# A change to a kernel

A Trainium2 kernel in Tile for eight cores. Each change is traced through the code before it is run; then its result is given, and at the end why.

## The inputs

From the reference program:

~~~python
kernel_name = 'mk_xattn_ffn_d1_seqx_r2_e8ff2b'
~~~

The reference program's inputs, by name, type and shape, before any split over the cores:

~~~text
x: bfloat16 [2, 2048, 512]
ctx_768: bfloat16 [2, 77, 384]
L0_xattn_Wq: bfloat16 [512, 1024]
L0_xattn_Wk: bfloat16 [384, 1024]
L0_xattn_Wv: bfloat16 [384, 1024]
L0_xattn_Wout: bfloat16 [1024, 512]
L0_xattn_bout: bfloat16 [512]
L0_ffn_W_r: bfloat16 [512, 512]
L0_ffn_W_k: bfloat16 [512, 512]
L0_ffn_W_v: bfloat16 [512, 512]
L0_ffn_mu_r: bfloat16 [512]
L0_ffn_mu_k: bfloat16 [512]
~~~

## The kernel

This version passes the check below.

~~~python
import concourse.bass as bass
from concourse import mybir
from concourse.libnrt import (
    CoreAddress,
    get_dma_mask_from_physical,
    logical_to_physical_core_id,
)
from concourse.masks import make_identity
BF = mybir.dt.bfloat16
F32 = mybir.dt.float32
ACT = mybir.ActivationFunctionType
ALU = mybir.AluOpType
AX = mybir.AxisListType
ET = mybir.EngineType
N_CORES = 8
HEADS = 8
KEYS = 154
TAIL = KEYS - 128
D = 512
NT = 4
SCALE = 1.5 * 128 ** -0.5
def input_shard_spec():
    cores = ("core_a", "core_b", "hbm")
    return {
        "x": ("core_a", ("core_b", "hbm"), None),
        "L0_xattn_Wk": (None, cores),
        "L0_xattn_Wv": (None, cores),
        "L0_xattn_Wout": (cores, None),
        "L0_ffn_W_r": (("core_a", "core_b"), "hbm"),
        "L0_ffn_W_k": (("core_a", "core_b"), "hbm"),
        "L0_ffn_W_v": (("core_a", "core_b"), "hbm"),
    }
def route(arm, src, dst):
    base = arm.logical - arm.logical % N_CORES
    s = logical_to_physical_core_id(base + src, 0)
    d = logical_to_physical_core_id(base + dst, 0)
    a = CoreAddress.from_physical(d)
    return a.pnc, a.rid, get_dma_mask_from_physical(s, d)
ORDER = """
    stx3:V w12:P:0 w0:P:1 ctx:P:2 stx0:V w10:P:3 pwx3:G w9:P:0 w11:P:1 w8:P:3 ctxc:V w6:P:0 pwx0:G apx3:V
    w7:P:1 k:P:3 ltx3:P:0 apx0:V kc:A w5:P:2 kl_:G lcx3:V w4:P:1 ltx0:P:3 v:P:2 q00:P:1 lcx0:V vc:V bm_:P:0
    qc00:A bt_:P:3 bmc:V q01:P:2 btc:V stx1:V q41:P:1 btd:G qc01:A bl_:G stx2:V s30:P:0 pwx1:G mu:P:0 f:P:3
    mx30:V qc41:A q40:P:2 pwx2:G fc:A apx1:V ex30:A muc:V apx2:V mub:G s00:P:1 qc40:V ltx1:P:1 ltx2:P:0
    lcx1:V w2:P:2 lcx2:V w1:P:2 s31:P:0 mx00:V q02:P:2 mx31:V ex00:A q62:P:1 qc02:V iv30:V n301:V ex31:A
    q22:P:0 n303:V nt30:G qc62:V n302:G iv00:V n300:V n002:V s01:P:1 n000:G n003:V n001:V t30:P:2 qc22:A
    iv31:V mx01:V nt00:G q42:P:1 n313:A n311:G n312:A fc2:A nt31:V tc30:V n310:A s10:P:0 fl_:G qc42:V ex01:A
    t00:P:0 t31:P:3 tc00:V a30:P:2 tc31:V mx10:V s11:P:1 iv01:V n010:V ex10:A n013:G nt01:V a31:P n011:V
    mx11:V n012:G ex11:A t01:P:1 iv10:V x13:V s20:P:0 nt10:G a00:P:0 n100:V sty3:V n103:G n101:G n102:A
    iv11:V tc01:A mx20:V pwy3:G s21:P:1 n111:A t10:P:3 n112:A mx21:V a01:P n110:A nt11:G ex20:A apy3:V
    tc10:V n113:G lty3:P:2 x10:V t11:P:1 lcy3:A a10:P:3 tc11:V ex21:A hc:V iv20:V sty0:V hs:G nt20:G a11:P
    n203:V n202:V pwy0:G n201:A n200:V iv21:V n212:A n210:V nt21:V n213:A n211:V t20:P:0 x11:V t21:P:2
    apy0:A w3:P:1 tc20:V tc21:A lty0:P:1 sty1:V a20:P:3 lcy0:A ht:V md0:V pwy1:G a21:P mm0:V apy1:A mx_0:V
    lty1:P:0 x12:V fk0:P:2 lcy1:A sty2:V fr00:P:1 kr0:A md1:V pwy2:G fr01:P:3 th00:A ks0:V mm1:V th01:A
    fy00:P:0 apy2:A mx_1:V fy01:P:2 lty2:P:1 g00:V fk1:P:3 g01:V ob00:V ob01:V em0:G fr1:P:0 lcy2:V kr1:A
    md2:V md3:G ks1:A mm2:V th1:A fy1:P:2 em1:G mx_2:V mm3:G fk2:P:1 g1:V ob1:V fr2:P:3 kr2:A em2:G ks2:V
    mx_3:V th2:A fy2:P:0 fk3:P:2 g2:V ob2:V fr30:P:1 kr3:A fr31:P:3 em3:G th30:A ks3:V th31:A fy30:P:0
    fy31:P:2 g30:V ob30:V g31:V em4:G ob31:V em5:G
"""
def schedule(ops):
    return [(w.split(":") + [0])[:3] for w in ORDER.split()]
def kernel(tc, ins, outs):
    nc = tc.nc
    out = outs[0]
    x = ins["x"]
    ctx = ins["ctx_768"]
    wq, wk = ins["L0_xattn_Wq"], ins["L0_xattn_Wk"]
    wv, wo = ins["L0_xattn_Wv"], ins["L0_xattn_Wout"]
    bout = ins["L0_xattn_bout"]
    fr, fk, fv = ins["L0_ffn_W_r"], ins["L0_ffn_W_k"], ins["L0_ffn_W_v"]
    mur, muk = ins["L0_ffn_mu_r"], ins["L0_ffn_mu_k"]
    pe, dve, act, pool, sp = nc.tensor, nc.vector, nc.scalar, nc.gpsimd, nc.sync
    groups = [list(range(N_CORES))]
    with (
        tc.sbuf_pool(name="const", bufs=1) as cp,
        tc.psum_pool(name="psum", bufs=1) as pp,
        tc.tile_pool(name="dram", bufs=1, space=bass.MemoryType.DRAM) as dp,
    ):
        kall = cp.tile([128, N_CORES, KEYS], BF, name="kall")
        ball = cp.tile([128, N_CORES, D], BF, name="ball")
        fall = cp.tile([128, N_CORES, 768], BF, name="fall")
        taild = dp.tile([N_CORES, TAIL, D], BF, name="taild")
        halo = cp.tile([128, 4], BF, name="halo")
        recv = cp.tile([128, NT, N_CORES, D], BF, name="recv")
        dve.memset(halo[:], 0.0)
        mhalf = cp.tile([128, 1], F32, name="mhalf")
        dve.memset(mhalf[:], -0.5)
        zeros = cp.tile([128, D], BF, name="zeros")
        dve.memset(zeros[:], 0.0)
        et = cp.tile([128, NT, 2, 128], BF, name="et")
        dve.memset(et[:], 0.0)
        warm = cp.tile([128, 1], F32, name="warm")
        act.activation(warm[:], mhalf[:], ACT.Exp)
        ident = cp.tile([128, 128], BF, name="ident")
        make_identity(nc, ident[:])
        ctx_s = cp.tile([77, 2, 384], BF, name="ctx_s")
        wv_s = cp.tile([128, 3, 128], BF, name="wv_s")
        wo_s = cp.tile([128, D], BF, name="wo_s")
        xs = cp.tile([128, NT, D], BF, name="xs")
        wq_s = cp.tile([128, 4, 1024], BF, name="wq_s")
        wk_s = cp.tile([128, 3, 128], BF, name="wk_s")
        f_s = cp.tile([128, 3, 256], BF, name="f_s")
        mu8 = cp.tile([8, 128], BF, name="mu8")
        bo_s = cp.tile([128, D], BF, name="bo_s")
        xr = x.rearrange("b (t p) c -> p (b t) c", p=128)
        wqr = wq.rearrange("(k p) n -> p k n", p=128)
        sp.dma_start(out=xs[:, 3, :], in_=xr[:, 3, :])
        sp.dma_start(out=ctx_s[:], in_=ctx.rearrange("b m c -> m b c"))
        sp.dma_start(out=xs[:, 0, :], in_=xr[:, 0, :])
        sp.dma_start(out=wk_s[:], in_=wk.rearrange("(k p) n -> p k n", p=128))
        sp.dma_start(out=wq_s[:, :, 0:512], in_=wqr[:, :, 0:512])
        sp.dma_start(out=wv_s[:], in_=wv.rearrange("(k p) n -> p k n", p=128))
        sp.dma_start(out=wo_s[:], in_=wo[:, :])
        sp.dma_start(out=bo_s[:], in_=bout[:].unsqueeze(0).broadcast_to([128, D]))
        sp.dma_start(out=wq_s[:, :, 512:1024], in_=wqr[:, :, 512:1024])
        sp.dma_start(out=xs[:, 1:3, :], in_=xr[:, 1:3, :])
        for m, w in enumerate((fr, fk, fv)):
            sp.dma_start(out=f_s[:, m, :], in_=w[:, :])
        sp.dma_start(out=mu8[0:4, :], in_=mur.rearrange("(k p) -> k p", p=128))
        sp.dma_start(out=mu8[4:8, :], in_=muk.rearrange("(k p) -> k p", p=128))
        bankS = [pp.tile([128, 2, 512], F32, name=f"bs{i}") for i in range(2)]
        bankM = [pp.tile([128, 512], F32, name=f"bm{i}") for i in range(4)]
        slot = {}
        def M(key):
            return bankM[slot[key]]
        def MB(key, n):
            return bankM[slot[key]][:].bitcast(BF)[:, 0:n]
        def S(key):
            return bankS[slot[key]]
        def sb(name, shape, dt=BF):
            return cp.tile(shape, dt, name=name)
        xT = sb("xT", [128, 4, D])
        qT = sb("qT", [128, HEADS, D])
        kT = sb("kT", [128, KEYS])
        ctxT = sb("ctxT", [128, 3, KEYS])
        x1 = sb("x1", [128, NT, D], F32)
        x2T = sb("x2T", [128, 4, 2 + D])
        hsrc = sb("hsrc", [128, 4])
        ob = sb("ob", [128, NT, D])
        btail = sb("btail", [4 * TAIL, 2, D])
        vT = sb("vT", [128, KEYS])
        bmine = sb("bmine", [128, D])
        tails = sb("tails", [TAIL, D])
        fmine = sb("fmine", [128, 768])
        mu = sb("mu", [128, 2, 4, 128])
        muT = sb("muT", [128, 8])
        fr_ = fall[:].rearrange("p (j a) (m c d) -> p m a c j d", a=2, m=3, c=2)
        def wT(m, c):
            return fr_[:, m, c // 2, c % 2]
        ops = []
        fns = {}
        E = {"P": pe, "V": dve, "A": act, "G": pool}
        def op(name, eng, fn, deps="", alloc=None, free="", at=0, lag=0):
            ops.append(dict(
                name=name, eng=eng, deps=deps.split(), at=at, lag=lag,
                alloc=tuple(alloc.split(":")) if alloc else None,
                free=[tuple(f.split(":")) for f in free.split()]))
            fns[name] = fn
        def copy(e, dst, src):
            (act.copy if e is act else e.tensor_copy)(dst, src)
        def mm(n, k=1):
            return {"P": int(k * max(64, n) * 0.52) + 10}
        def ln(key, src, dst, deps, cost, at=0):
            flex = "A" in cost
            nbias = sb(f"nm{key}", [128, 1], F32) if flex else None
            st = sb(f"st{key}", [128, 6], F32)
            mv = sb(f"mv{key}", [128, 2], F32)
            rstd = sb(f"rs{key}", [128, 1], F32)
            xn = sb(f"xn{key}", [128, D])
            def stats(e):
                dve.bn_stats(st[:], src)
                dve.bn_aggr(mv[:], st[:])
            def power(e):
                pool.tensor_scalar(rstd[:], mv[:, 1:2], 1e-5, None, ALU.add)
                pool.tensor_tensor(rstd[:], rstd[:], mhalf[:], ALU.pow)
                if flex:
                    pool.tensor_scalar(nbias[:], mv[:, 0:1], rstd[:], -1.0, ALU.mult, ALU.mult)
            def apply(e):
                if e is act:
                    act.activation(xn[:], src, ACT.Identity, bias=nbias[:], scale=rstd[:])
                else:
                    dve.tensor_scalar(xn[:], src, mv[:, 0:1], rstd[:], ALU.subtract, ALU.mult)
            def turn(e):
                p = MB(f"lt{key}", 512)
                for c in range(4):
                    pe.transpose(p[:, c * 128:(c + 1) * 128], xn[:, c * 128:(c + 1) * 128], ident[:])
            def take(e):
                copy(e, dst, MB(f"lt{key}", 512).rearrange("p (c t) -> p c t", c=4))
            op(f"st{key}", {"V": 805}, stats, deps, at=at)
            op(f"pw{key}", {"G": 1060 if flex else 785}, power, f"st{key}")
            op(f"ap{key}", cost, apply, f"pw{key}")
            op(f"lt{key}", mm(128, 4), turn, f"ap{key}", alloc=f"M:lt{key}")
            op(f"lc{key}", {"A": 478, "V": 331}, take, f"lt{key}", free=f"M:lt{key}")
        AT = dict(x3=2450, ctx=2820, x0=3150, wk=3700, wq0=5300, wv=5850, wo=6250, bo=6600, wq1=8200, x1=9000, x2=9000, f=9600, mu=10200)
        pos = {3: 0, 0: 1, 1: 2, 2: 3}
        for t in (3, 0, 1, 2):
            ln(f"x{t}", xs[:, t, :], xT[:, :, pos[t] * 128:(pos[t] + 1) * 128], "", {"V": 323}, at=AT[f"x{t}"])
        def ctx_t(e):
            p = MB("ctx", 3 * 156).rearrange("p (c k) -> p c k", c=3)
            for c in range(3):
                for b in range(2):
                    pe.transpose(p[:, c, b * 78:b * 78 + 77], ctx_s[:, b, c * 128:(c + 1) * 128], ident[0:77, 0:77])
        def ctx_c(e):
            copy(e, ctxT[:].rearrange("p c (b m) -> p c b m", b=2),
                 MB("ctx", 3 * 156).rearrange("p (c b m) -> p c b m", c=3, b=2)[:, :, :, 0:77])
        op("ctx", mm(77, 6), ctx_t, at=AT["ctx"], alloc="M:ctx")
        op("ctxc", {"V": 305}, ctx_c, "ctx", free="M:ctx")
        def k_mm(e):
            for c in range(3):
                pe.matmul(M("k")[:, 0:KEYS], wk_s[:, c, :], ctxT[:, c, :], start=c == 0, stop=c == 2)
        def k_c(e):
            act.mul(kT[:], M("k")[:, 0:KEYS], SCALE)
        def k_send(e):
            inc = cc.remote_dma_broadcast_einops(kall[:], kT[:], remote_sem=s_k, repeat="R p f -> S p R f")
            cc.wait_inc(s_k, inc, acquire=[kall[:]])
        op("k", mm(154, 3), k_mm, "ctxc", alloc="M:k", at=AT["wk"])
        op("kc", {"A": 180}, k_c, "k", free="M:k")
        op("kl_", {"G": 120}, k_send, "kc")
        op("kl", {"D": 1000}, None, "kl_+250", at=7700, lag=1000)
        def make_q(h, g):
            n, w0, w = ((4, 0, 128), (4, 128, 128), (2, 256, 256))[g]
            def run(e):
                p = M(f"q{h}{g}")
                for i in range(n):
                    for c in range(4):
                        pe.matmul(
                            p[:, i * w:(i + 1) * w], wq_s[:, c, (h + i) * 128:(h + i + 1) * 128],
                            xT[:, c, w0:w0 + w], start=c == 0, stop=c == 3)
            def take(e):
                copy(e, qT[:, h:h + n, w0:w0 + w], M(f"q{h}{g}")[:].rearrange("p (i t) -> p i t", i=n))
            op(f"q{h}{g}", mm(512, 4), run, ("lcx3", "lcx0", "lcx1 lcx2")[g], alloc=f"M:q{h}{g}",
               at=AT["wq0" if h < 4 else "wq1"])
            op(f"qc{h}{g}", {"A": 478, "V": 602}, take, f"q{h}{g}", free=f"M:q{h}{g}")
        for g in range(3):
            for h in range(0, 8, 4 if g < 2 else 2):
                make_q(h, g)
        def softmax(t, half):
            u = f"{t}{half}"
            ts_ = slice(pos[t] * 128, (pos[t] + 1) * 128)
            ex = sb(f"e{u}", [128, 4, KEYS])
            sm = sb(f"sm{u}", [128, 4], F32)
            nb = sb(f"nb{u}", [128, 4], F32)
            rs = sb(f"ri{u}", [128, 4], F32)
            eT = sb(f"eT{u}", [128, 5, 128])
            def scores(e):
                for i in range(4):
                    pe.matmul(
                        S(f"s{u}")[:, i // 2, (i % 2) * KEYS:(i % 2 + 1) * KEYS],
                        qT[:, half * 4 + i, ts_], kall[:, half * 4 + i, :], start=True, stop=True)
            def peak(e):
                dve.tensor_reduce(
                    nb[:].rearrange("p (b h) -> p b h", b=2),
                    S(f"s{u}")[:, :, 0:2 * KEYS].rearrange("p b (h k) -> p b h k", h=2),
                    AX.X, ALU.max, negate=True)
            def expo(e):
                for i in range(4):
                    act.activation(
                        ex[:, i, :], S(f"s{u}")[:, i // 2, (i % 2) * KEYS:(i % 2 + 1) * KEYS],
                        ACT.Exp, bias=nb[:, i:i + 1], accum_out=sm[:, i:i + 1])
            def inv(e):
                dve.reciprocal(rs[:], sm[:])
            def norm_tail(e):
                e.tensor_tensor(
                    et[:, t, half, 0:104].rearrange("p (h k) -> p h k", h=4), ex[:, :, 128:KEYS],
                    rs[:].unsqueeze(2).broadcast_to([128, 4, TAIL]), ALU.mult)
            def norm(i):
                def run(e):
                    v = ex[:, i, 0:128]
                    if e is act:
                        act.activation(v, v, ACT.Copy, scale=rs[:, i:i + 1])
                    else:
                        e.tensor_scalar(v, v, rs[:, i:i + 1], None, ALU.mult)
                return run
            def turn(e):
                p = MB(f"t{u}", 640)
                for i in range(4):
                    pe.transpose(p[:, i * 128:(i + 1) * 128], ex[:, i, 0:128], ident[:])
                pe.transpose(p[:, 512:640], et[:, t, half, :], ident[:])
            def take(e):
                copy(e, eT[:], MB(f"t{u}", 640).rearrange("p (i t) -> p i t", i=5))
            def attend(e):
                o = M(f"o{t}")
                for i in range(4):
                    pe.matmul(o[:], eT[:, i, :], ball[:, half * 4 + i, :], start=half == 0 and i == 0, stop=False)
                pe.matmul(o[:], eT[0:104, 4, :], btail[:, half, :], start=False, stop=half == 1)
            op(f"s{u}", mm(154, 4), scores, "kl " + (f"qc{half * 4}{pos[t]}" if pos[t] < 2 else f"qc{half * 4}2 qc{half * 4 + 2}2"), alloc=f"S:s{u}")
            op(f"mx{u}", {"V": 706}, peak, f"s{u}")
            op(f"ex{u}", {"A": 1464}, expo, f"mx{u}", free=f"S:s{u}")
            op(f"iv{u}", {"V": 95}, inv, f"ex{u}")
            op(f"nt{u}", {"V": 177, "G": 330}, norm_tail, f"iv{u}")
            for i in range(4):
                op(f"n{u}{i}", {"V": 163, "G": 574, "A": 260}, norm(i), f"iv{u}")
            op(f"t{u}", mm(128, 5), turn, f"nt{u} " + " ".join(f"n{u}{i}" for i in range(4)), alloc=f"M:t{u}")
            op(f"tc{u}", {"A": 584, "V": 398}, take, f"t{u}", free=f"M:t{u}")
            op(f"a{u}", mm(512, 5), attend, "bl bt " + (f"tc{u} t{t}1" if half == 0 else f"tc{u} a{t}0"),
               alloc=f"M:o{t}" if half == 0 else None)
        for t in range(NT):
            softmax(t, 0)
            softmax(t, 1)
        def after(t):
            def add(e):
                dve.tensor_tensor(x1[:, t, :], M(f"o{t}")[:], xs[:, t, :], ALU.add)
            op(f"x1{t}", {"V": 602}, add, f"a{t}1", free=f"M:o{t}")
            ln(f"y{t}", x1[:, t, :], x2T[:, :, 2 + t * 128:2 + (t + 1) * 128], f"x1{t}", {"V": 456, "A": 478})
        for t in range(NT):
            after(t)
        def v_mm(e):
            for c in range(3):
                pe.matmul(M("v")[:, 0:KEYS], wv_s[:, c, :], ctxT[:, c, :], start=c == 0, stop=c == 2)
        def v_c(e):
            copy(e, vT[:], M("v")[:, 0:KEYS])
        def b_tail(e):
            pe.matmul(M("bt")[0:TAIL, :], vT[:, 128:KEYS], wo_s[:], start=True, stop=True)
        def b_tail_c(e):
            dve.scalar_tensor_tensor(tails[:], bo_s[0:TAIL, :], 1.0 / HEADS, M("bt")[0:TAIL, :], ALU.mult, ALU.add)
        def b_main(e):
            pe.matmul(M("bm")[:], vT[:, 0:128], wo_s[:], start=True, stop=True)
        def b_main_c(e):
            dve.scalar_tensor_tensor(bmine[:], bo_s[:], 1.0 / HEADS, M("bm")[:], ALU.mult, ALU.add)
        def b_send_tail(e):
            inc = cc.remote_dma_broadcast_einops(taild[:], tails[:], remote_sem=s_t, repeat="R p f -> S R p f")
            cc.wait_inc(s_t, inc, acquire=[taild[:]])
            sp.dma_start(out=btail[:], in_=taild[:].rearrange("(g h) p f -> (h p) g f", g=2))
        def b_send(e):
            inc = cc.remote_dma_broadcast_einops(ball[:], bmine[:], remote_sem=s_b, repeat="R p f -> S p R f")
            cc.wait_inc(s_b, inc, acquire=[ball[:]])
        op("v", mm(154, 3), v_mm, "ctxc", alloc="M:v", at=AT["wv"])
        op("vc", {"V": 225}, v_c, "v", free="M:v")
        op("bt_", mm(512), b_tail, "vc", alloc="M:bt", at=AT["wo"])
        op("btc", {"V": 602}, b_tail_c, "bt_", free="M:bt", at=AT["bo"])
        op("bm_", mm(512), b_main, "vc", alloc="M:bm", at=AT["wo"])
        op("bmc", {"V": 602}, b_main_c, "bm_", free="M:bm", at=AT["bo"])
        op("btd", {"G": 120}, b_send_tail, "btc kl_")
        op("btD", {"D": 600}, None, "btd+250", lag=2000, at=9000)
        op("bt", {"D": 640}, None, "btD", lag=1500)
        op("bl_", {"G": 120}, b_send, "bmc btd")
        op("bl", {"D": 2910}, None, "bl_+250", lag=1000)
        def f_mm(e):
            p = MB("f", 768).rearrange("p (m c d) -> p m c d", m=3, c=2)
            for m in range(3):
                for c in range(2):
                    pe.transpose(p[:, m, c, :], f_s[:, m, c * 128:(c + 1) * 128], ident[:])
        def f_c(e):
            p = MB("f", 768)
            copy(e, fmine[:, 0:512], p[:, 0:512])
        def f_c2(e):
            act.mul(fmine[:, 512:768], MB("f", 768)[:, 512:768], 0.5)
        def f_send(e):
            inc = cc.remote_dma_broadcast_einops(fall[:], fmine[:], remote_sem=s_f, repeat="R p f -> S p R f")
            cc.wait_inc(s_f, inc, acquire=[fall[:]])
        op("f", mm(128, 6), f_mm, at=AT["f"], alloc="M:f")
        op("fc", {"V": 331, "A": 478}, f_c, "f")
        op("fc2", {"A": 264}, f_c2, "f fc ex31", free="M:f")
        op("fl_", {"G": 120}, f_send, "fc fc2 bl_")
        op("fl", {"D": 4370}, None, "fl_+250", lag=1000)
        def mu_t(e):
            pe.transpose(MB("mu", 8), mu8[:], ident[0:8, 0:8])
        def mu_c(e):
            copy(e, muT[:], MB("mu", 8))
        def mu_b(e):
            pool.tensor_copy(
                mu[:].rearrange("p m c t -> p (m c) t"),
                muT[:].unsqueeze(2).broadcast_to([128, 8, 128]))
        op("mu", mm(64), mu_t, at=AT["mu"], alloc="M:mu")
        op("muc", {"V": 70}, mu_c, "mu", free="M:mu")
        op("mub", {"G": 980}, mu_b, "muc")
        def h_c(e):
            dve.tensor_copy(hsrc[:].unsqueeze(2), x2T[:, :, 1 + D:2 + D])
        def h_send(e):
            for arm in tc.SwitchCoreId([ET.Pool], n=128):
                r = arm.logical % N_CORES
                if r % 4 != 3:
                    pid, rid, mask = route(arm, r, r + 1)
                    cc.remote_dma(
                        halo[:], hsrc[:], remote_sem=s_h,
                        pid=pid, routing_id=rid, dma_engine_mask=mask,
                    )
                if r % 4:
                    mask = route(arm, r - 1, r)[2]
                    cc.wait_inc(s_h, mask.bit_count(), acquire=[halo[:]])
        def h_take(e):
            dve.tensor_copy(x2T[:, :, 1:2], halo[:].unsqueeze(2))
        op("hc", {"V": 71}, h_c, "lcy3")
        op("hs", {"G": 500}, h_send, "hc fl", lag=2500)
        op("ht", {"V": 75}, h_take, "hs")
        def ffn(t):
            cur = x2T[:, :, 2 + t * 128:2 + (t + 1) * 128]
            prv = x2T[:, :, 1 + t * 128:1 + (t + 1) * 128]
            d = sb(f"d{t}", [128, 4, 128])
            dm = sb(f"dm{t}", [128, 2, 4, 128])
            mx = sb(f"mixed{t}", [128, 2, 4, 128])
            ka = sb(f"ka{t}", [128, 4, 128])
            kr = sb(f"kr{t}", [128, 4, 128])
            th = sb(f"th{t}", [128, D])
            g = sb(f"g{t}", [128, D], F32)
            def m_d(e):
                e.tensor_tensor(d[:], cur, prv, ALU.subtract)
            def m_dm(e):
                e.tensor_tensor(dm[:], d[:].unsqueeze(1).broadcast_to([128, 2, 4, 128]), mu[:], ALU.mult)
            def m_x(e):
                dve.tensor_tensor(mx[:], dm[:], prv.unsqueeze(1).broadcast_to([128, 2, 4, 128]), ALU.add)
            def k_mm(e):
                pk = M(f"fk{t}")
                for j in range(4):
                    for c in range(4):
                        pe.matmul(pk[:, j * 128:(j + 1) * 128], wT(1, c)[:, j, :], mx[:, 1, c, :], start=c == 0, stop=c == 3)
            def k_r(e):
                act.activation(kr[:], M(f"fk{t}")[:].rearrange("p (j t) -> p j t", j=4), ACT.Relu)
            def k_s(e):
                if e is act:
                    act.activation(ka[:], kr[:], ACT.Square)
                else:
                    e.tensor_tensor(ka[:], kr[:], kr[:], ALU.mult)
            def r_mm(a, b, key):
                def run(e):
                    for c in range(4):
                        pe.matmul(
                            M(key)[:, 0:b - a].rearrange("p (n d) -> p n d", d=128), mx[:, 0, c, :],
                            wT(0, c)[:, a // 128:b // 128, :], start=c == 0, stop=c == 3)
                return run
            def r_t(a, b, key):
                def run(e):
                    act.activation(th[:, a:b], M(key)[:, 0:b - a], ACT.Tanh, scale=0.5)
                return run
            def y_mm(a, b, key):
                def run(e):
                    for c in range(4):
                        pe.matmul(
                            M(key)[:, 0:b - a].rearrange("p (n d) -> p n d", d=128), ka[:, c, :],
                            wT(2, c)[:, a // 128:b // 128, :], start=c == 0, stop=c == 3)
                return run
            def y_g(a, b, key):
                def run(e):
                    dve.scalar_tensor_tensor(g[:, a:b], th[:, a:b], 1.0, M(key)[:, 0:b - a], ALU.add, ALU.mult)
                return run
            def y_o(a, b):
                def run(e):
                    e.tensor_tensor(ob[:, t, a:b], g[:, a:b], x1[:, t, a:b], ALU.add)
                return run
            op(f"md{t}", {"V": 335, "G": 1150}, m_d, f"lcy{t} " + (f"lcy{t - 1}" if t else "ht"))
            op(f"mm{t}", {"V": 602, "G": 2300}, m_dm, f"md{t} mub")
            op(f"mx_{t}", {"V": 602}, m_x, f"mm{t}")
            op(f"fk{t}", mm(128, 16), k_mm, f"mx_{t} fl", alloc=f"M:fk{t}")
            op(f"kr{t}", {"A": 478}, k_r, f"fk{t}", free=f"M:fk{t}")
            op(f"ks{t}", {"V": 335, "A": 450, "G": 1150}, k_s, f"kr{t}")
            n0 = (0, 2, 3, 4)[t]
            parts = [(n0, 0, D, "")] if t in (1, 2) else [(n0, 0, 256, "0"), (n0 + 1, 256, 512, "1")]
            for n, a, b, sfx in parts:
                key, kr_ = f"fy{t}{sfx}", f"fr{t}{sfx}"
                op(kr_, mm((b - a), 4), r_mm(a, b, kr_), f"mx_{t} fl", alloc=f"M:{kr_}")
                op(f"th{t}{sfx}", {"A": 50 + (b - a) * 428 // 512}, r_t(a, b, kr_), kr_, free=f"M:{kr_}")
                op(key, mm((b - a), 4), y_mm(a, b, key), f"ks{t}", alloc=f"M:{key}")
                op(f"g{t}{sfx}", {"V": 60 + (b - a) * 542 // 512}, y_g(a, b, key), f"{key} th{t}{sfx}", free=f"M:{key}")
                op(f"ob{t}{sfx}", {"V": 60 + (b - a) * 542 // 512, "G": 60 + (b - a) * 1160 // 512}, y_o(a, b), f"g{t}{sfx}")
                i = n
                pieces = [p[0:3] for p in parts] if t == 3 else [(n, a, b)]
                op(f"em{i}", {"G": 250}, None if t == 3 and sfx == "0" else emit(t, pieces),
                   f"ob{t}{sfx}" + (f" em{i - 1}" + "+1400" * (i != 5) if i else ""))
                op(f"so{i}", {"D": (b - a) * 2920 // 512}, None, f"em{i}+3400", lag=1750)
        outr = out.rearrange("b (r t p) c -> p t (b r) c", t=NT, p=128)
        def emit(t, pieces):
            def run(e):
                for arm in tc.SwitchCoreId([ET.Pool, ET.SP], n=128):
                    r = arm.logical % N_CORES
                    for i, a, b in pieces:
                        if r:
                            pid, rid, mask = route(arm, r, 0)
                            cc.remote_dma(
                                recv[:, t, r, a:b], ob[:, t, a:b], remote_sem=s_o[i],
                                pid=pid, routing_id=rid, dma_engine_mask=mask,
                            )
                        else:
                            sp.dma_start(out=outr[:, t, 0, a:b], in_=ob[:, t, a:b])
                    if not r:
                        for i, a, b in pieces:
                            n = sum(route(arm, q, 0)[2].bit_count() for q in range(1, N_CORES))
                            cc.wait_inc(s_o[i], n, acquire=[recv[:, t, :, a:b]])
                            sp.dma_start(out=outr[:, t, 1:, a:b], in_=recv[:, t, 1:, a:b])
            return run
        for t in range(NT):
            ffn(t)
        def spin(i):
            return lambda e: pe.matmul(M(f"w{i}")[:, 0:256], zeros[:, 0:128], zeros[:, 0:256], start=True, stop=True)
        for i in range(13):
            op(f"w{i}", {"P": 135}, spin(i), alloc=f"M:w{i}", free=f"M:w{i}", at=2450)
        plan = schedule(ops)
        alloc = {o["name"]: o["alloc"] for o in ops}
        with (
            tc.collective(
                replica_groups=groups,
                sems=7 + NT,
                shared_outs=[kall[:], ball[:], fall[:], taild[:], halo[:], recv[:]],
            ) as cc,
            tc.manual_schedule(),
        ):
            s_b, s_f, s_t, s_h, s_k = cc.sems[0:5]
            s_o = cc.sems[5:7 + NT]
            for i in range(4):
                pe.matmul(bankM[3][:], zeros[:, 0:128], zeros[:], start=True, stop=True)
            for name, e, si in plan:
                if alloc[name]:
                    slot[alloc[name][1]] = int(si)
                if fns[name]:
                    fns[name](E.get(e))
~~~

## The check

Each version is built for the chip and then run in the instruction-level simulator with its race detector on. The run must end, and the outputs must be finite and agree with the reference within bounds. A version can fail by a data race, a semaphore race, a deadlock, NaN or inf, wrong values, a read of memory that it has not written, or a refusal by the build. The simulator fills memory that was never written with NaN and refuses most reads of bytes that still belong to an earlier tile. Tile gives a tile its slot at its first write; tiles of one tag take their slots in the order in which the code first writes them, while other ready work may be reordered; a deadlock over slots is found when the kernel is built. The race detector takes semaphore waits and drains, with what follows from them, as order. Queue order serves between TensorE's matmuls and transposes, except in the row-tile case below; on another engine it does not order a compute instruction's write after an earlier compute instruction's read, whatever the distance. It also counts as data races, when nothing orders them, two engines on one PSUM bank and 32-partition quadrant, reads included; two matmuls from different row tiles of one tiling mode into one bank and quadrant; and two Pool instructions in which different Q7 cores both read or both write the same 16 partitions, the cores being counted from each operand's start partition. A wait on an engine's compute instruction covers its earlier compute instructions. Most reads of SBUF or PSUM bytes last written under another tensor's name are refused, padding included.

## Change 1, to the kernel above

~~~diff
--- before.py
+++ after.py
@@ -37,24 +37,24 @@
     a = CoreAddress.from_physical(d)
     return a.pnc, a.rid, get_dma_mask_from_physical(s, d)
 ORDER = """
-    stx3:V w12:P:0 w0:P:1 ctx:P:2 stx0:V w10:P:3 pwx3:G w9:P:0 w11:P:1 w8:P:3 ctxc:V w6:P:0 pwx0:G apx3:V
-    w7:P:1 k:P:3 ltx3:P:0 apx0:V kc:A w5:P:2 kl_:G lcx3:V w4:P:1 ltx0:P:3 v:P:2 q00:P:1 lcx0:V vc:V bm_:P:0
-    qc00:A bt_:P:3 bmc:V q01:P:2 btc:V stx1:V q41:P:1 btd:G qc01:A bl_:G stx2:V s30:P:0 pwx1:G mu:P:0 f:P:3
-    mx30:V qc41:A q40:P:2 pwx2:G fc:A apx1:V ex30:A muc:V apx2:V mub:G s00:P:1 qc40:V ltx1:P:1 ltx2:P:0
-    lcx1:V w2:P:2 lcx2:V w1:P:2 s31:P:0 mx00:V q02:P:2 mx31:V ex00:A q62:P:1 qc02:V iv30:V n301:V ex31:A
-    q22:P:0 n303:V nt30:G qc62:V n302:G iv00:V n300:V n002:V s01:P:1 n000:G n003:V n001:V t30:P:2 qc22:A
-    iv31:V mx01:V nt00:G q42:P:1 n313:A n311:G n312:A fc2:A nt31:V tc30:V n310:A s10:P:0 fl_:G qc42:V ex01:A
-    t00:P:0 t31:P:3 tc00:V a30:P:2 tc31:V mx10:V s11:P:1 iv01:V n010:V ex10:A n013:G nt01:V a31:P n011:V
-    mx11:V n012:G ex11:A t01:P:1 iv10:V x13:V s20:P:0 nt10:G a00:P:0 n100:V sty3:V n103:G n101:G n102:A
-    iv11:V tc01:A mx20:V pwy3:G s21:P:1 n111:A t10:P:3 n112:A mx21:V a01:P n110:A nt11:G ex20:A apy3:V
-    tc10:V n113:G lty3:P:2 x10:V t11:P:1 lcy3:A a10:P:3 tc11:V ex21:A hc:V iv20:V sty0:V hs:G nt20:G a11:P
-    n203:V n202:V pwy0:G n201:A n200:V iv21:V n212:A n210:V nt21:V n213:A n211:V t20:P:0 x11:V t21:P:2
-    apy0:A w3:P:1 tc20:V tc21:A lty0:P:1 sty1:V a20:P:3 lcy0:A ht:V md0:V pwy1:G a21:P mm0:V apy1:A mx_0:V
-    lty1:P:0 x12:V fk0:P:2 lcy1:A sty2:V fr00:P:1 kr0:A md1:V pwy2:G fr01:P:3 th00:A ks0:V mm1:V th01:A
-    fy00:P:0 apy2:A mx_1:V fy01:P:2 lty2:P:1 g00:V fk1:P:3 g01:V ob00:V ob01:V em0:G fr1:P:0 lcy2:V kr1:A
-    md2:V md3:G ks1:A mm2:V th1:A fy1:P:2 em1:G mx_2:V mm3:G fk2:P:1 g1:V ob1:V fr2:P:3 kr2:A em2:G ks2:V
-    mx_3:V th2:A fy2:P:0 fk3:P:2 g2:V ob2:V fr30:P:1 kr3:A fr31:P:3 em3:G th30:A ks3:V th31:A fy30:P:0
-    fy31:P:2 g30:V ob30:V g31:V em4:G ob31:V em5:G
+    stx3:V w12:P:0 w0:P:1 ctx:P:2 stx0:V w10:P:3 pwx3:G w9:P:0 w11:P:1 ctxc:V w7:P:3 pwx0:G w8:P:0 apx3:V
+    w6:P:1 k:P:3 ltx3:P:0 kc:A apx0:V kl_:G w5:P:2 lcx3:V w4:P:1 ltx0:P:3 v:P:2 lcx0:V q00:P:1 vc:V bt_:P:0
+    bm_:P:3 qc00:A btc:V q01:P:2 bmc:V btd:G stx1:V q40:P:1 qc01:A bl_:G stx2:V s30:P:0 pwx1:G mu:P:0 qc40:A
+    f:P:3 mx30:V q41:P:2 pwx2:G fc:A muc:V apx1:V mub:G ex30:A ltx1:P:1 apx2:V ltx2:P:0 lcx1:V s31:P:1
+    lcx2:V qc41:A w1:P:1 mx31:V s00:P:0 q22:P:1 iv30:V ex31:A n300:V n302:V n301:G nt30:V q02:P:0 n303:V
+    qc22:V mx00:V s01:P:1 fc2:A qc02:A q62:P:2 mx01:V fl_:G ex00:A iv31:V nt31:V n310:G t30:P:1 n312:V
+    n311:V q42:P:3 n313:V qc62:A tc30:V ex01:A iv00:V nt00:V n000:V s10:P:0 n002:V n001:G t31:P:0 mx10:V
+    a30:P:1 qc42:A tc31:V iv01:V ex10:A n003:G n012:V s11:P:1 nt01:V n013:G n011:V t00:P:2 n010:V mx11:V
+    a31:P tc00:V ex11:A iv10:V n102:V s20:P:0 n101:V nt10:G n100:G x13:V t01:P:0 n103:V a00:P:3 iv11:V
+    tc01:A n111:V sty3:V n110:A nt11:G n112:G n113:A t10:P:2 s21:P:1 mx20:V pwy3:G a01:P mx21:V tc10:A
+    ex20:A apy3:V t11:P:1 x10:V lty3:P:0 a10:P:2 tc11:A lcy3:V hc:V ex21:A sty0:V hs:G a11:P iv20:V n200:V
+    pwy0:G n203:A n201:V iv21:V nt20:V n202:A n210:V n211:A t20:P:3 n213:V n212:A x11:V apy0:A w3:P:0 w2:P:1
+    tc20:V nt21:G t21:P:0 tc21:A lty0:P:1 sty1:V a20:P:2 lcy0:A ht:V pwy1:G md0:V a21:P mm0:V apy1:A mx_0:V
+    lty1:P:3 x12:V lcy1:A fk0:P:0 sty2:V fr0:P:1 md1:V pwy2:G ks0:V th0:A mm1:V fy0:P:2 apy2:A mx_1:V
+    lty2:P:3 fk1:P:0 g0:V lcy2:V md2:V fr1:P:1 ks1:V ob0:G em0:G mm2:V fy1:P:2 th1:A mx_2:V md3:G fk2:P:3
+    g1:V ob1:V fr20:P:0 ks2:V em1:G fr21:P:1 th20:A mm3:V fy20:P:2 th21:A mx_3:V fy21:P:3 g20:V fk3:P:0
+    ob20:V g21:V em2:G ob21:V fr30:P:1 ks3:V em3:G fr31:P:2 th30:A fy30:P:3 th31:A fy31:P:0 g30:V ob30:V
+    g31:V em4:G ob31:V em5:G
 """
 def schedule(ops):
     return [(w.split(":") + [0])[:3] for w in ORDER.split()]
@@ -389,7 +389,6 @@
             dm = sb(f"dm{t}", [128, 2, 4, 128])
             mx = sb(f"mixed{t}", [128, 2, 4, 128])
             ka = sb(f"ka{t}", [128, 4, 128])
-            kr = sb(f"kr{t}", [128, 4, 128])
             th = sb(f"th{t}", [128, D])
             g = sb(f"g{t}", [128, D], F32)
             def m_d(e):
@@ -403,13 +402,9 @@
                 for j in range(4):
                     for c in range(4):
                         pe.matmul(pk[:, j * 128:(j + 1) * 128], wT(1, c)[:, j, :], mx[:, 1, c, :], start=c == 0, stop=c == 3)
-            def k_r(e):
-                act.activation(kr[:], M(f"fk{t}")[:].rearrange("p (j t) -> p j t", j=4), ACT.Relu)
             def k_s(e):
-                if e is act:
-                    act.activation(ka[:], kr[:], ACT.Square)
-                else:
-                    e.tensor_tensor(ka[:], kr[:], kr[:], ALU.mult)
+                pk = M(f"fk{t}")[:].rearrange("p (j t) -> p j t", j=4)
+                dve.scalar_tensor_tensor(ka[:], pk, 0.0, pk, ALU.max, ALU.mult)
             def r_mm(a, b, key):
                 def run(e):
                     for c in range(4):
@@ -437,13 +432,12 @@
                     e.tensor_tensor(ob[:, t, a:b], g[:, a:b], x1[:, t, a:b], ALU.add)
                 return run
             op(f"md{t}", {"V": 335, "G": 1150}, m_d, f"lcy{t} " + (f"lcy{t - 1}" if t else "ht"))
-            op(f"mm{t}", {"V": 602, "G": 2300}, m_dm, f"md{t} mub")
+            op(f"mm{t}", {"V": 602}, m_dm, f"md{t} mub")
             op(f"mx_{t}", {"V": 602}, m_x, f"mm{t}")
             op(f"fk{t}", mm(128, 16), k_mm, f"mx_{t} fl", alloc=f"M:fk{t}")
-            op(f"kr{t}", {"A": 478}, k_r, f"fk{t}", free=f"M:fk{t}")
-            op(f"ks{t}", {"V": 335, "A": 450, "G": 1150}, k_s, f"kr{t}")
-            n0 = (0, 2, 3, 4)[t]
-            parts = [(n0, 0, D, "")] if t in (1, 2) else [(n0, 0, 256, "0"), (n0 + 1, 256, 512, "1")]
+            op(f"ks{t}", {"V": 602}, k_s, f"fk{t}", free=f"M:fk{t}")
+            n0 = (0, 1, 2, 4)[t]
+            parts = [(n0, 0, D, "")] if t in (0, 1) else [(n0, 0, 256, "0"), (n0 + 1, 256, 512, "1")]
             for n, a, b, sfx in parts:
                 key, kr_ = f"fy{t}{sfx}", f"fr{t}{sfx}"
                 op(kr_, mm((b - a), 4), r_mm(a, b, kr_), f"mx_{t} fl", alloc=f"M:{kr_}")
@@ -452,9 +446,9 @@
                 op(f"g{t}{sfx}", {"V": 60 + (b - a) * 542 // 512}, y_g(a, b, key), f"{key} th{t}{sfx}", free=f"M:{key}")
                 op(f"ob{t}{sfx}", {"V": 60 + (b - a) * 542 // 512, "G": 60 + (b - a) * 1160 // 512}, y_o(a, b), f"g{t}{sfx}")
                 i = n
-                pieces = [p[0:3] for p in parts] if t == 3 else [(n, a, b)]
-                op(f"em{i}", {"G": 250}, None if t == 3 and sfx == "0" else emit(t, pieces),
-                   f"ob{t}{sfx}" + (f" em{i - 1}" + "+1400" * (i != 5) if i else ""))
+                pieces = [p[0:3] for p in parts] if sfx else [(n, a, b)]
+                op(f"em{i}", {"G": 250}, None if sfx == "0" else emit(t, pieces),
+                   f"ob{t}{sfx}" + (f" em{i - 1}" + "+1400" * (sfx != "1") if i else ""))
                 op(f"so{i}", {"D": (b - a) * 2920 // 512}, None, f"em{i}+3400", lag=1750)
         outr = out.rearrange("b (r t p) c -> p t (b r) c", t=NT, p=128)
         def emit(t, pieces):
~~~

### Trace

1. The diff, hunk by hunk.
   - `ORDER` is rewritten: new issue order, new bank numbers for `bankM` 0–3 and `bankS` 0–1, some engines moved.
   - The `kr{t}` SBUF tile goes.
   - `k_r` (ScalarE Relu out of `fk{t}`) goes. `k_s` becomes one VectorE instruction reading the `fk{t}` bank and writing `ka{t}`.
   - `mm{t}` loses its Pool cost. `ks{t}` now depends on `fk{t}` and frees its bank.
   - `n0` becomes `(0, 1, 2, 4)`, so tiles 0 and 1 are whole and tiles 2 and 3 split.
   - `emit` is skipped for suffix "0", and `pieces` covers both halves when split.

2. Can a bank be retaken before its reader is issued? `slot[alloc[name][1]] = int(si)` only names a bank, so each consumer must come earlier in `ORDER` than the next owner.
   - Opening: ctx:2 is read by ctxc before w5:2. k:3 is read by kc before ltx0:3. ltx3:0 is read by lcx3 before bt_:0. ltx0:3 is read by lcx0 before bm_:3. v:2 is read by vc before q01:2.
   - q00:1 is read by qc00 before q40:1, and bt_:0 by btc before mu:0. bm_:3 is read by bmc before f:3, and f:3 by fc and fc2 before q42:3.
   - The opening holds.

3. Middle trips.
   - q40:1, qc40, ltx1:1, lcx1, w1:1, q22:1, qc22, t30:1, tc30, a30:1, a31, x13, t11:1, tc11, w2:1 is a clean chain on bank 1.
   - Bank 2: q41, qc41, q62, qc62, t00, tc00, t10, tc10, a10, a11, x11, a20, a21, x12, fy0, g0, fy1, g1, fy20, g20, fr31, th31.
   - Bank 3: q42, qc42, a00, a01, x10, t20, tc20, lty1, lcy1, lty2, lcy2, fk2, ks2, fy21, g21, fy30, g30.
   - Bank 0: ltx2, lcx2, q02, qc02, t31, tc31, t01, tc01, lty3, lcy3, w3, t21, tc21, fk0, ks0, fk1, ks1, fr20, th20, fk3, ks3, fy31, g31.
   - Every owner is drained before the next one.

4. Bank 1 at the end: lty0, lcy0, fr0, th0, fr1, th1, fr21, th21, fr30, th30. For `bankS`, slot 0 carries s30, s00, s10, s20 and slot 1 carries s31, s01, s11, s21. Each is followed by its `mx` and `ex` before the next owner; ex11, for instance, precedes s21. No partial sum is lost.

5. Is any producer now behind its reader?
   - s30 follows qc00; s31 follows qc40; s00 follows qc01; s01 follows qc41; s10 follows qc02 and qc22; s11 follows qc42 and qc62.
   - t00 comes after nt00, n000, n002, n001 and n003. t10 comes after n102, n101, nt10, n100 and n103. t21 comes after n210, n211, n213, n212 and nt21.
   - All `kl_`, `btd`, `bl_` and `fl_` sends precede the first readers of `kall`, `btail`, `ball` and `fall`.
   - `hs` precedes `ht`, and `ht` precedes `md0`. md3:G follows lcy3 and lcy2. All thirteen `w` entries appear.
   - The order is sound.

6. Output semaphores. `sems=7 + NT` is 11, and `cc.sems[5:7 + NT]` gives six. Tile 0 uses `s_o[0]` and tile 1 uses `s_o[1]`; em3 sends tile 2 on 2 and 3; em5 sends tile 3 on 4 and 5. em2 and em4 have None and are skipped by `if fns[name]`. em3 follows ob20 and ob21, and em5 follows ob30 and ob31. Each semaphore gets one piece's arrivals, so no wait mixes increments. Columns 0:256 and 256:512 cover every tile.

7. Engine moves. ob0:G adds `g0` and `x1`, both SBUF, so Pool touches no PSUM. nt31, n302 and similar entries are VectorE work on SBUF. `qc` copies on ScalarE read PSUM, which is legal. Pool operands start at partition 0, so the cores keep their own partitions. Nothing here reaches a forbidden memory.

8. The removed `kr` tile: does anything still read it? Its only readers were the Square activation and `e.tensor_tensor(ka[:], kr[:], kr[:], ALU.mult)`, both deleted. The `kr_` that remains is a Python string for the `fr` key. This closes.

9. The replacement: `pk = M(f"fk{t}")[:].rearrange(...)`, then `dve.scalar_tensor_tensor(ka[:], pk, 0.0, pk, ALU.max, ALU.mult)`. The algebra is max(p,0)·p, which equals relu(p)² for either sign. Shapes are [128, 4, 128] on both inputs and on `ka`. The output is bf16 in SBUF, so the PSUM write-dtype rule does not apply. The four column groups are complete before `ks`.

10. Are the operands legal for VectorE? Both tensor inputs, `pk` and `pk`, lie in a `bankM` tile, which is PSUM; 0.0 is an immediate. The Trainium skill's PSUM page says a VectorE instruction may take at most one tensor input from PSUM. Given two, the second is read as zeros with no error. The exempt cases are pointer scalars and the match-pair instructions, and this is neither. The neighbouring instructions keep to the rule: `y_g` takes `th` from SBUF and one PSUM input, and `b_main_c` takes `bo_s` and one PSUM input.

11. Following it with numbers: for p = 3, max(3, 0) · 0 = 0 instead of 9; for p = -2 the result is 0 as well. So `ka` is all zeros for t = 0..3. The `fy` matmuls then sum zeros, `g` = (th + 1) · 0 = 0, and `ob` = 0 + `x1`. Every output loses its whole feed-forward term while staying finite. No printed line moves either operand to SBUF. Whether a builder check refuses the instruction earlier is not visible in the printed lines.

12. Weighing. Banks, producers, semaphores and engine moves hold. The one fault is the double PSUM operand of `k_s`, met on every core and every tile whatever the schedule. By the stated behaviour it gives finite, wrong outputs. A refusal at build is the main alternative, and a simulator that reads both operands would let it pass. The forecast is wrong values.

Verdict before the run: it gives wrong values (chance of passing: 30 in 100).

### Result

The version was refused by the build.

~~~text
AssertionError: scalar_tensor_tensor: in0 and in1 cannot both be in PSUM; an instruction reads at most one non-scalar input from PSUM (copy one to SBUF first)
~~~

## Trying a fix

Step 10 found this fault. In `k_s` both in0 and in1 of `scalar_tensor_tensor` are `pk`, a view of `M(f"fk{t}")` in PSUM, and the message allows one. The repair needs an SBUF operand for the square; no other printed instruction takes two PSUM inputs.

~~~diff
--- before.py
+++ after.py
@@ -405,5 +405,6 @@
             def k_s(e):
                 pk = M(f"fk{t}")[:].rearrange("p (j t) -> p j t", j=4)
-                dve.scalar_tensor_tensor(ka[:], pk, 0.0, pk, ALU.max, ALU.mult)
+                dve.tensor_scalar(ka[:], pk, 0.0, None, ALU.max)
+                dve.tensor_tensor(ka[:], ka[:], ka[:], ALU.mult)
             def r_mm(a, b, key):
                 def run(e):
~~~

The first instruction reads one PSUM input and the second only SBUF, so the refusal goes. `ka` takes the bf16 rounding that `kr` had, and then the same square. No tile is added, and the bank has its last read in `ks`. The new risk is the in-place write after read on `ka`, which covers identical elements; `power` already works in place on `rstd`. A fault hidden in the new `ORDER` remains possible, though its banks recount cleanly. Chance of passing: 88 in 100.

The patched version passed the check.

The run confirms that with one PSUM operand the build accepts `k_s`, and that the new `ORDER` passes beside it; the patched version was not run on a chip. The patch cures the fault: the square now reads SBUF alone. It gives up the fusion into one instruction, so `ks` issues two, but keeps the work on VectorE and the `kr{t}` tile gone. The other hunks were not tested singly. No printed place shows the same slip.

## Why change 1 failed

The deciding rule is the one in the build's message, which the Trainium skill's PSUM page also states for the hardware: a VectorE instruction takes at most one tensor input from PSUM. The kernel before the change was protected by `k_r`, through which ScalarE read the bank once with `ACT.Relu` into SBUF, so that the square had only `kr` to read.

On a chip. The build refuses this version, so no program exists and nothing reaches a chip.

The trace in hindsight. Step 10 reached the cause. The error is in steps 11 and 12, which carried the operand on to "`ka` is all zeros" and chose wrong values, ranking a refusal second. Step 11 set the builder aside as "not visible in the printed lines". But the check builds a version before it runs it, and a refusal by the build is one of the failures in its list. That the skill page describes silent zeros tells what the hardware does with the instruction, not that a builder lets it through. The rule is static: both operands' memory is known when the call is made. The 30 for a pass was too high for a rule found broken on every tile.

Steps 3, 5 and 6 hold on the banks, the sends and the six output semaphores, and the patched version passed with all of them unchanged.

To carry over. When a change fuses an evacuating copy into a two-input VectorE instruction, check that at most one tensor input is in PSUM; where both operands' memory is fixed at the call, expect a build refusal before wrong values.
